# A change to a kernel

A Trainium2 kernel in raw Bass. Each change is traced through the code before it is run; then its result is given, and at the end why.

## The inputs

The reference program's inputs, by name, type and shape:

~~~text
x: float32 [2, 64, 64, 128]
L0_conv_w_in: float32 [512, 128]
L0_conv_conv_w: float32 [256, 1, 3, 3]
L0_conv_conv_b: float32 [256]
L0_conv_x_proj_w: float32 [4, 40, 256]
L0_conv_dt_w: float32 [4, 256, 8]
L0_conv_dt_b: float32 [4, 256]
L0_conv_A_logs: float32 [1024, 16]
L0_conv_Ds: float32 [1024]
L0_conv_ln_w: float32 [256]
L0_conv_ln_b: float32 [256]
L0_conv_w_out: float32 [128, 256]
L1_conv_W_exp: float32 [256, 128]
L1_conv_b_exp: float32 [256]
L1_conv_W_con: float32 [128, 128]
L1_conv_b_con: float32 [128]
L2_attn_W_qkv: float32 [384, 128]
L2_attn_W_out: float32 [128, 128]
L2_attn_b_out: float32 [128]
L2_attn_gn_w: float32 [128]
L2_attn_gn_b: float32 [128]
L2_ffn_sigma: float32 [16]
L2_ffn_phi: float32 [4096, 16]
L2_ffn_M_u: float32 [4, 3, 128, 128]
L2_ffn_M_phi_plus: float32 [4, 16, 128, 128]
L2_ffn_M_phi_minus: float32 [4, 16, 128, 128]
L2_ffn_log_weights: float32 [4]
L2_ffn_gumbel: float32 [4]
L3_attn_W1: float32 [256, 16]
L3_attn_b1: float32 [16]
L3_attn_w2: float32 [16, 1]
L3_attn_b2: float32 [1]
L3_ffn_router_w: float32 [128, 8]
L3_ffn_router_b: float32 [8]
L3_ffn_expert_w: float32 [8, 128, 128]
L3_ffn_expert_b: float32 [8, 128]
~~~

## The kernel

This version passes the check below. Parts that the changes do not touch are left out, as marked.

~~~python
from contextlib import ExitStack
import concourse.bass as bass
from concourse import mybir
F32 = mybir.dt.float32
BF16 = mybir.dt.bfloat16
R32 = mybir.dt.float32r
ACT = mybir.ActivationFunctionType
ALU = mybir.AluOpType
AX_X = mybir.AxisListType.X
P = 128
B = 2
HH = WW = 64
L = HH * WW
N = B * L
CH = 512
NC = N // CH
CB = L // CH
ROWS = CH // WW
PAD = WW + 2
FREE = 2
LAST = 1
# ... lines 22 to 36 left out
    return bass.AP(tensor=ap.tensor, offset=ap.offset, ap=[a[0], [0, n]] + a[1:])
def inside(ap, n):
    return bass.AP(tensor=ap.tensor, offset=ap.offset, ap=[list(x) for x in ap.ap] + [[0, n]])
# ... lines 40 to 43 left out
    def sb(self, name, shape, dt=F32):
        return self.ctx.enter_context(self.nc.sbuf_tensor(name, shape, dt))
    def ps(self, name, shape, dt=F32):
        return self.ctx.enter_context(self.nc.psum_tensor(name, shape, dt))
    def sem(self, name):
        self.sems.append(self.nc.alloc_semaphore(name))
        return self.sems[-1]
# ... lines 51 to 54 left out
                def _(pool):
                    for s in self.sems:
                        pool.sem_clear(s)
            for s in self.sems:
                self.nc.release_semaphore(s)
class Steps:
    def __init__(self, eng, sem, base=0):
        self.eng, self.sem, self.base, self.n = eng, sem, base, 0
    def __call__(self, ins):
        self.n += 1
        ins.then_inc(self.sem, 1)
        self.eng.wait_ge(self.sem, self.base + self.n)
# ... lines 67 to 72 left out
            def _(sp):
                for q in range(4):
                    w = N // 4
                    sp.dma_start(xt[:, q * w:(q + 1) * w], x_cm[:, q * w:(q + 1) * w]).then_inc(x_loaded, 16)
                sp.wait_ge(x_loaded, 64)
def group_stats(nc, xt, cm, gscale, gshift, name):
    with ExitStack() as ctx:
# ... lines 80 to 88 left out
        step = p.sem(name + "_step")
# ... lines 90 to 114 left out
            def _(pe):
                pe.wait_ge(moments_ready, 1)
                pe.matmul(pg[:, 0:2 * B], cm("gmat"), ex[:, :, :].rearrange("p b s -> p (b s)"),
                          start=True, stop=True).then_inc(group_ready, 1)
            @block.scalar
            def _(act):
                act.wait_ge(var_ready, 1)
                act.activation(std[:, :], var[:, :], ACT.Sqrt, bias=cm("eps")).then_inc(std_ready, 1)
def conv_branch(nc, b, xt, cm, wa, gscale, gshift, xc):
    with ExitStack() as ctx:
# ... lines 125 to 140 left out
        with nc.Block() as block:
            @block.gpsimd
            def _(pool):
                pool.memset(pad[:, :, :, :], 0.0).then_inc(pad_zeroed, 1)
            @block.vector
            def _(dve):
# ... lines 147 to 154 left out
                    dve.tensor_scalar(diag[:, tap, :], cm("ident"), wa("conv_w", tap), None, ALU.mult).then_inc(diag_ready, 1)
                for c in range(CB):
# ... lines 157 to 162 left out
                    for tap in range(9):
                        dy, dx = divmod(tap, 3)
                        some = pad[:, 1, c * ROWS + dy:(c + 1) * ROWS + dy, dx:dx + WW]
# ... lines 166 to 196 left out
            def _(act):
                act.preload_act_table(ACT.Silu)
                act.wait_ge(pad_zeroed, 1)
                def put(c):
                    act.wait_ge(xi_ready, c + 1)
                    for half in range(2):
                        ins = act.activation(pad[:, half, c * ROWS + 1:(c + 1) * ROWS + 1, 1:1 + WW],
# ... lines 204 to 218 left out
def selective_scan(nc, b, cm, wa, xproj, dtw, xc, y, bcd):
    with ExitStack() as ctx:
# ... lines 221 to 273 left out
        def piece(t_x, k, c, half=None):
            c = c if k < 2 else c * -1 + (CB - 1)
            some = bass.ds(c * ROWS, ROWS)
# ... lines 277 to 297 left out
        with nc.Block() as block:
# ... lines 299 to 356 left out
            def _(act):
# ... lines 358 to 392 left out
                def save(n, k, t):
                    last = CH - 1 if k < 2 else 0
                    act.wait_ge(scanned, t * H2 + (2 * n + 2 + LAST * 2))
                    act.activation(state[:, k % 2, :, n:n + 1], h[H_AT[n]][:, :, last:last + 1],
                                   ACT.Copy).then_inc(state_saved, 1)
                def put_y(k, c, t):
                    act.wait_ge(y_summed, t * H2 + (H2 + 2 * HR))
                    act.activation(piece(y, k, c), grid(ps_y[:, :, :]), ACT.Copy).then_inc(y_added, 1)
                def work(k, c, t, s, before, after):
                    act.wait_ge(delta_ready, t + (1 + LAST))
                    for n in range(NS):
                        for half in range(2):
                            act.wait_ge(scanned, t * H2 + (2 * n + half + 1))
                            act.activation(da[half][:, :], delta[s][:, half, :], ACT.Exp,
                                           scale=neg_a[:, k, half, n:n + 1]).then_inc(da_ready, 1)
# ... lines 408 to 421 left out
            def _(dve):
# ... lines 423 to 454 left out
                def scale_b(n, t, s):
# ... lines 456 to 458 left out
                    if not (isinstance(t, int) and t == 0 and n < NR):
                        dve.wait_ge(scanned, t * H2 + (2 * (n - NR + 1) + 2 * LAST))
# ... lines 461 to 491 left out
            def _(pool):
                pool.memset(state[:, :, :, :], 0.0).then_inc(state_reset, 1)
                def prepare(n, k, c, t, s):
                    if n == 10:
                        pool.wait_ge(delta_ready, t + (1 + LAST))
                        pool.tensor_tensor(grid(u[s][:, :, :]), grid(delta[s][:, :, :]), piece(xc, k, c),
                                           ALU.mult).then_inc(u_ready, 1)
                def scale_b(n, t, s):
# ... lines 500 to 504 left out
                    if not (isinstance(t, int) and t == 0 and n < NR):
                        pool.wait_ge(scanned, t * H2 + (2 * (n - NR + 1) + 2 * LAST))
# ... lines 507 to 555 left out
def gated_output(nc, b, xt, cm, wa, gscale, gshift, y, z):
# ... lines 557 to 565 left out
            def _(dve):
                dve.sem_inc(z_mul, FREE)
                with dve.Fori(0, CB // 2) as i:
                    for s in range(2):
                        t = 2 * i + s
                        dve.wait_ge(z_mul, t + 1)
                        dve.tensor_scalar(xn[s][:, :], xt[:, bass.ds(t * CH + b * L, CH)], gscale[:, b:b + 1],
                                          gshift[:, b:b + 1], ALU.mult, ALU.add).then_inc(xn_ready, 1)
            @block.tensor
            def _(pe):
                pe.sem_inc(z_ready, FREE)
                with pe.Fori(0, CB // 2) as i:
                    for s in range(2):
                        t = 2 * i + s
                        pe.wait_ge(xn_ready, t + 1)
                        pe.wait_ge(z_ready, t + 1)
                        for half in range(2):
                            mm = pe.matmul(psz[s][:, half, :], wa("win", (2 + half) * P, P), xn[s][:, :],
                                           start=True, stop=True)
                        mm.then_inc(z_mul, 1)
            @block.scalar
            def _(act):
                act.preload_act_table(ACT.Silu)
                with act.Fori(0, CB // 2) as i:
                    for s in range(2):
                        t = 2 * i + s
                        act.wait_ge(z_mul, t + (1 + FREE))
                        act.activation(z[:, :, bass.ds(t * CH, CH)], psz[s][:, :, :], ACT.Silu).then_inc(z_ready, 1)
    with ExitStack() as ctx:
# ... lines 595 to 612 left out
        with nc.Block() as block:
# ... lines 614 to 637 left out
            def _(act):
                act.preload_act_table_set(LN_SET)
                with act.Fori(0, CB // 2) as i:
                    for s in range(2):
                        t = 2 * i + s
                        act.wait_ge(d_ready, t + 1)
                        act.activation(sq[s][:, :, :], d[s][:, :, :], ACT.Square).then_inc(sq_ready, 1)
                    for s in range(2):
                        t = 2 * i + s
                        act.wait_ge(var_ready, t + 1)
                        act.activation(lv[s][:, :], psv[s][:, :], ACT.Ln, bias=cm("eps")).then_inc(ln_ready, 1)
                        act.wait_ge(ln_ready, t + 1)
                        act.activation(lv[s][:, :], lv[s][:, :], ACT.Exp, scale=-0.5).then_inc(rstd_ready, 1)
            @block.vector
            def _(dve):
                with dve.Fori(0, CB // 2) as i:
# ... lines 654 to 658 left out
                    for s in range(2):
# ... lines 660 to 665 left out
                        for half in range(2):
                            ins = dve.scalar_tensor_tensor(d[s][:, half, :], d[s][:, half, :], wa("ln_b", half),
                                                           z[:, half, bass.ds(t * CH, CH)], ALU.add, ALU.mult)
                        ins.then_inc(gated, 1)
# ... lines 670 to 674 left out
def ema_gate(nc, xt, cm, wb, gscale, gshift):
    with ExitStack() as ctx:
# ... lines 677 to 696 left out
        with nc.Block() as block:
# ... lines 698 to 762 left out
            def _(act):
                act.wait_ge(const_step, 1)
                for b in range(B):
                    with act.Fori(0, CB // 2) as i:
                        for s in range(2):
                            c = 2 * i + s
                            act.wait_ge(expanded, c + (b * CB + 1 + FREE))
                            act.activation(gate[:, b, :, bass.ds(c * ROWS, ROWS)].rearrange("p w h -> p h w"),
                                           psg[s][:, :].rearrange("p (h w) -> p h w", w=WW), ACT.Identity,
                                           bias=b01[:, :], scale=0.1).then_inc(gate_ready, 1)
                act.preload_act_table(ACT.Sigmoid)
                for b in range(B):
                    act.wait_ge(averaged, b + 1)
                    row = gate[:, b].rearrange("p w h -> p (w h)")
                    with act.Fori(0, CB) as c:
                        part = row[:, bass.ds(c * CH, CH)]
                        act.activation(part, part, ACT.Sigmoid).then_inc(sig_ready, 1)
def layer_norm(nc, xt, cm, u, name):
    G = 4
    with ExitStack() as ctx:
# ... lines 783 to 795 left out
        with nc.Block() as block:
            @block.tensor
            def _(pe):
                with pe.Fori(0, NC // G) as i:
                    for s in range(G):
                        t = i * G + s
                        pe.matmul(psm[s][:, :], cm("ones128"), xt[:, bass.ds(t * CH, CH)],
                                  start=True, stop=True).then_inc(mean_ready, 1)
                    for s in range(G):
                        t = i * G + s
                        pe.wait_ge(sq_ready, t + 1)
                        pe.matmul(psv[s][:, :], cm("ones128"), sq[s][:, :],
                                  start=True, stop=True).then_inc(var_ready, 1)
            @block.scalar
            def _(act):
                act.preload_act_table_set(LN_SET)
                with act.Fori(0, NC // G) as i:
                    for s in range(G):
                        t = i * G + s
                        act.wait_ge(d_ready, t + 1)
                        act.activation(sq[s][:, :], d[s][:, :], ACT.Square).then_inc(sq_ready, 1)
                    for s in range(G):
                        t = i * G + s
                        act.wait_ge(var_ready, t + 1)
                        act.activation(lv[s][:, :], psv[s][:, :], ACT.Ln, bias=cm("eps")).then_inc(ln_ready, 1)
                        act.wait_ge(ln_ready, t + 1)
                        act.activation(lv[s][:, :], lv[s][:, :], ACT.Exp, scale=-0.5).then_inc(rstd_ready, 1)
            @block.vector
            def _(dve):
                dve.sem_inc(u_ready, LAST)
                with dve.Fori(0, NC // G) as i:
                    dve.wait_ge(u_ready, i * G + LAST)
# ... lines 828 to 837 left out
def linear_attention(nc, xt, cm, wc, u):
    H, DH = 4, 32
    J = CH // P
    with ExitStack() as ctx:
# ... lines 842 to 849 left out
        with ExitStack() as inner:
# ... lines 851 to 853 left out
            uf = [p2.sb(f"uf{s}", [P, CH]) for s in range(2)]
# ... lines 855 to 887 left out
            with nc.Block() as block:
                @block.tensor
                def _(pe):
                    pe.sem_inc(k_copied, FREE)
                    pe.sem_inc(vt_ready, LAST)
                    pe.sem_inc(q_shifted, LAST)
                    pe.sem_inc(kt_ready, LAST)
                    pe.sem_inc(ctx_added, LAST)
                    pe.sem_inc(qt_ready, LAST)
# ... lines 897 to 902 left out
                    with pe.Fori(0, NC // 2) as i:
                        for s in range(2):
# ... lines 905 to 919 left out
                            pe.wait_ge(kt_ready, t + (1 + LAST))
                            pe.wait_ge(vt_ready, t + (1 + LAST))
# ... lines 922 to 933 left out
                def _(act):
# ... lines 935 to 937 left out
                    with act.Fori(0, NC // 2) as i:
                        for s in range(2):
                            t = 2 * i + s
                            act.wait_ge(k_mul, t + 1)
                            act.activation(k_flat[:, bass.ds(t * CH, CH)], psk[s][:, :], ACT.Copy).then_inc(k_copied, 1)
                    act.wait_ge(nmax_ready, 1)
                    act.wait_ge(k_copied, NC + FREE)
                    for b in range(B):
                        with act.Fori(0, CB // 2) as i:
                            for s in range(2):
# ... lines 948 to 950 left out
                                act.wait_ge(q_shifted, t + (1 + LAST))
                                act.activation(q1[:, :, :], q1[:, :, :], ACT.Exp).then_inc(q_exp, 1)
                                act.wait_ge(kt_mul, t + 1)
                                act.activation(kt[:, :, :], ps_kt[:, :, :], ACT.Copy).then_inc(kt_ready, 1)
                                act.wait_ge(qt_mul, t + (1 + LAST))
                                act.activation(q_flat[:, bass.ds(t * CH, CH)], ps_qt[:, :], ACT.Copy,
                                               scale=DH ** -0.5).then_inc(qt_ready, 1)
                @block.vector
                def _(dve):
# ... lines 960 to 969 left out
                    dve.wait_ge(kmax_ready, NC)
# ... lines 971 to 975 left out
                    dve.sem_inc(qt_mul, LAST)
                    dve.sem_inc(ctx_mul, LAST)
                    for b in range(B):
                        with dve.Fori(0, CB // 2) as i:
                            for s in range(2):
                                t = 2 * i + (s + b * CB)
                                dve.wait_ge(vq_mul, t + 1)
                                dve.tensor_copy(uf[s][:, :], u[:, bass.ds(t * CH, CH)]).then_inc(uf_ready, 1)
# ... lines 984 to 996 left out
                                dve.wait_ge(ctx_mul, t + (1 + LAST))
# ... lines 998 to 1000 left out
        with ExitStack() as inner:
# ... lines 1002 to 1013 left out
            step = p2.sem("m_step")
# ... lines 1015 to 1018 left out
            o_ready = p2.sem("o_ready")
# ... lines 1020 to 1027 left out
            with nc.Block() as block:
                @block.vector
                def _(dve):
                    link = Steps(dve, step)
                    link(dve.reciprocal(kinv[:, :], ctxs[:, :, P]))
                    for b in range(B):
                        ins = dve.scalar_tensor_tensor(ctxs[:, b, 0:P], ctxs[:, b, 0:P], kinv[:, b:b + 1], cm("heads"),
                                                       ALU.mult, ALU.mult)
                    ins.then_inc(ctx_ready, 1)
                    dve.wait_ge(m_mul, 1)
                    dve.tensor_copy(m_out[:, :, :], ps_m[:, :, :]).then_inc(m_ready, 1)
                    with dve.Fori(0, NC) as t:
                        dve.wait_ge(o_ready, t + (1 + FREE))
                        dve.bn_stats(stats[:, bass.ds(t, 1), :].rearrange("p a s -> p (a s)"),
                                     u[:, bass.ds(t * CH, CH)]).then_inc(stats_ready, 1)
                    dve.wait_ge(stats_ready, NC)
# ... lines 1044 to 1062 left out
                def _(pe):
# ... lines 1064 to 1068 left out
                    pe.sem_inc(o_ready, FREE)
                    for b in range(B):
                        with pe.Fori(0, CB // 2) as i:
                            for s in range(2):
                                t = 2 * i + (s + b * CB)
                                pe.wait_ge(o_ready, t + 1)
# ... lines 1075 to 1081 left out
                def _(act):
                    with act.Fori(0, NC // 2) as i:
                        for s in range(2):
                            t = 2 * i + s
                            act.wait_ge(o_mul, t + 1)
                            act.activation(u[:, bass.ds(t * CH, CH)], ps_o[s][:, :], ACT.Identity,
                                           bias=wc("b_out", 0)).then_inc(o_ready, 1)
# ... lines 1089 to 1091 left out
                    for b in range(B):
                        with act.Fori(0, CB) as c:
                            part = u[:, bass.ds(c * CH + b * L, CH)]
                            act.activation(part, part, ACT.Identity, scale=sc[:, b:b + 1],
                                           bias=sh[:, b:b + 1]).then_inc(o_scaled, 1)
def spectral_ffn(nc, xt, cm, wd, d, at):
# ... lines 1098 to 1103 left out
    with ExitStack() as ctx:
# ... lines 1105 to 1116 left out
        with ExitStack() as inner:
# ... lines 1118 to 1133 left out
            step = p2.sem("w_step")
# ... lines 1135 to 1139 left out
            with nc.Block() as block:
                @block.sync
                def _(sp):
# ... lines 1143 to 1145 left out
                    for i in range(S4):
                        if i >= 2:
                            sp.wait_ge(step, MIXED + 2 * (i - 1))
# ... lines 1149 to 1155 left out
                def _(pe):
                    pe.wait_ge(phi_loaded, 32)
                    taps = phi_sb[:, :].rearrange("j (x s k) -> j s x k", s=2, k=K)
                    for m in range(8):
                        kind, past, part = m // 4, m // 2 % 2, m % 2
                        if m >= 4:
                            pe.wait_ge(table_copied, m - 3)
                        pe.matmul(ps_f[m % 4][:, :], ft("table", past * P, P)[0:32, :],
                                  taps[:, kind, part * 32:(part + 1) * 32, :],
                                  start=True, stop=True).then_inc(table_mul, 1)
                @block.scalar
                def _(act):
                    act.activation(sig[:, :], wd("sigma", 0, K), ACT.Sqrt).then_inc(root, 1)
                    act.wait_ge(root, 1)
                    act.activation(sig[:, :], sig[:, :], ACT.Sqrt).then_inc(root, 1)
                    for m in range(8):
                        act.wait_ge(table_mul, m + 1)
                        kind, at_x = m // 4, m % 4 * 32
                        act.activation(tbl[:, kind, :].rearrange("p (g x k) -> p g x k", g=4, k=4)[:, :, at_x:at_x + 32, :],
                                       ps_f[m % 4][:, :].rearrange("p (x g k) -> p g x k", g=4, k=4),
                                       ACT.Copy).then_inc(table_copied, 1)
                    act.wait_ge(shifted, 1)
                    act.activation(small[:, 1, :], small[:, 0, :], ACT.Exp).then_inc(expd, 1)
                @block.vector
                def _(dve):
# ... lines 1181 to 1224 left out
                    for par in range(2):
                        part = msel[:, par, :].rearrange("p (k e) -> p k e", k=K)
# ... lines 1227 to 1232 left out
                    for r in range(2):
                        part, scaled = (some.rearrange("p (c j) -> p c j", j=4)
# ... lines 1235 to 1238 left out
        with ExitStack() as inner:
# ... lines 1240 to 1254 left out
            with nc.Block() as block:
# ... lines 1256 to 1281 left out
                def _(pe):
# ... lines 1283 to 1297 left out
                    def expand(b, m):
                        v = NM * b + m
                        pe.wait_ge(tok_copied, v + 1)
                        if m == 8:
                            pe.wait_ge(x_copied, NX * b + 15)
                            pe.matmul(ps_x[0][:, 0:2, :].rearrange("p i w -> p (i w)"), tok[v % 2][0:31, 0, :],
                                      ft("late")[0:31, :], start=True, stop=True).then_inc(x_mul, 1)
# ... lines 1305 to 1329 left out
                def _(act):
                    for b in range(B):
                        for m in range(NM):
                            v = NM * b + m
                            act.wait_ge(turned, v + 1)
                            if v >= 2:
                                act.wait_ge(x_mul, NX * b + 2 * m - 2 if m >= 2 else NX * b - 1 + m)
                            rows, some = (P, 4) if m < 8 else (31, 1)
                            act.activation(tok[v % 2][0:rows, 0:some, :], ps_t[v % 2][0:rows, 0:some, :],
                                           ACT.Copy).then_inc(tok_copied, 1)
        early.close()
        with ExitStack() as inner:
# ... lines 1342 to 1357 left out
            o_stored = p2.sem("s_o_stored")
# ... lines 1359 to 1370 left out
            with nc.Block() as block:
                @block.sync
                def _(sp):
                    def fetch(w, n):
                        kind, q = n // 4, n % 4
                        if n >= 4 or not isinstance(w, int) or w > 0:
                            sp.wait_ge(phi_split, UN * w + (n - 3))
                        run = table[kind, bass.ds(w * 4, 1), (2 * q * RB + 1) * 4:(2 * q * RB + 1 + RB) * 4]
                        sp.dma_start(phi_in[q][:, :, :].rearrange("p (f r) k -> p f (r k)", f=2),
                                     bass.AP(tensor=run.tensor, offset=run.offset,
                                             ap=[[4, RB], [2 * TB, 2], [TB, 2], [1, RB * 4]])).then_inc(phi_loaded[q], 16)
                    def store(w):
                        sp.wait_ge(o_copied, w + (1 + FREE))
                        sp.dma_start(spectrum[bass.ds(w, 1)].rearrange("o p n -> (o p) n"),
                                     slot(w)[:, 0:CH]).then_inc(o_stored, 16)
                    for n in range(UN):
                        fetch(0, n)
                    with sp.Fori(1, NW) as w:
                        for n in range(UN):
                            fetch(w, n)
                        store(w - 1)
                    store(NW - 1)
                    sp.wait_ge(o_stored, 16 * NW)
# ... lines 1394 to 1432 left out
                def _(act):
                    def round_x(w, s):
                        act.activation(x_hi[s][:, :].bitcast(R32), slot(w), ACT.Copy).then_inc(x_rounded, 1)
                    def round_phi(w, n):
# ... lines 1437 to 1439 left out
                        act.activation(phi_hi[n % 4][:, :, :].bitcast(R32), phi_in[n % 4][:, :, :], ACT.Copy).then_inc(phi_rounded, 1)
                    def out(w, s):
                        act.wait_ge(convolved, UN * w + UN)
                        act.activation(slot(w)[:, 0:CH], ps_o[s][:, :], ACT.Copy).then_inc(o_copied, 1)
                    def body(w, s, last):
                        for n in range(UN):
# ... lines 1446 to 1450 left out
                            for j in range(4):
# ... lines 1452 to 1454 left out
                                act.activation(v_hi[n % 2][:, :, j, :].bitcast(R32),
                                               ps_v[j][:, :].rearrange("p (k e) -> p k e", k=4), ACT.Copy).then_inc(v_rounded, 1)
# ... lines 1457 to 1499 left out
                def _(sp):
                    pairs = spectrum.rearrange("w (f r) n -> (w f) r n", f=2)
                    for q in range(RB // 2):
                        if q >= AHEAD:
                            sp.wait_ge(inverted, 2 * ((q - AHEAD) // 4 + 1))
                        for r in range(2):
                            sp.dma_start(got[q % AHEAD][64 * r:64 * r + 64, :], pairs[:, 2 * q + r, :]).then_inc(got_loaded[q % AHEAD], 16)
# ... lines 1507 to 1522 left out
                def _(dve):
                    for g in range(RB // 8):
                        for b in range(B):
                            dve.wait_ge(inverted, 2 * g + b + 1)
                            x = xt[:, b * L:(b + 1) * L].rearrange("p (j x) -> p x j", x=P)[:, 16 * g:16 * g + 16, :]
                            dve.tensor_tensor(x, x, ps_i[(2 * g + b) % 4][:, :, :], ALU.add).then_inc(x_added, 1)
def additive_attention(nc, xt, cm, we, u):
# ... lines 1530 to 1532 left out
    SEG = 8
    ST = TI // SEG
    QG = 4
    with ExitStack() as ctx:
# ... lines 1537 to 1541 left out
        with ExitStack() as inner:
            p2 = Place(nc, inner)
            uf = [p2.sb(f"auf{s}", [P, CH]) for s in range(2)]
# ... lines 1545 to 1557 left out
            with nc.Block() as block:
                @block.vector
                def _(dve):
# ... lines 1561 to 1570 left out
                    with dve.Fori(0, NC // 2) as i:
                        for s in range(2):
                            t = 2 * i + s
                            dve.wait_ge(mul_ready, t + 1)
                            dve.tensor_copy(uf[s][:, :], u[:, bass.ds(t * CH, CH)]).then_inc(uf_ready, 1)
# ... lines 1576 to 1585 left out
                    dve.wait_ge(f_summed, NC)
                    dve.tensor_scalar(f_flat, f_flat, we("b1", 0), None, ALU.add).then_inc(f_ready, 1)
                @block.tensor
                def _(pe):
                    pe.sem_inc(t_copied, FREE)
                    with pe.Fori(0, NC // 2) as i:
                        for s in range(2):
                            t = 2 * i + s
                            pe.wait_ge(uf_ready, t + 1)
                            pe.wait_ge(t_copied, t + 1)
                            for j in range(CH // P):
                                pe.transpose(ps_t[s][:, j * P:(j + 1) * P], uf[s][:, j * P:(j + 1) * P], cm("ident"))
                            pe.matmul(ps_g[s][:, :], we("w1g", 0, P), uf[s][:, :], start=True, stop=True)
                            pe.matmul(ps_f[s][:, :], we("w1f", 0, P), uf[s][:, :], start=True, stop=True)\
                                .then_inc(mul_ready, 1)
                @block.scalar
                def _(act):
                    with act.Fori(0, NC // 2) as i:
                        for s in range(2):
                            t = 2 * i + s
                            act.wait_ge(mul_ready, t + (1 + FREE))
                            act.activation(g_flat[:, bass.ds(t * CH, CH)], ps_g[s][:, :], ACT.Copy)
                            act.activation(xtok[:, bass.ds(t * 4, 4), 0:P],
                                           ps_t[s][:, :].rearrange("p (j c) -> p j c", c=P), ACT.Copy)\
                                .then_inc(t_copied, 1)
        acc = p.sb("a_acc", [P, B * TI, P + 1])
        with ExitStack() as inner:
            p2 = Place(nc, inner)
            TH = 3
# ... lines 1615 to 1621 left out
            ps_e = p2.ps("ps_e", [P, SEG, P])
# ... lines 1623 to 1647 left out
            with nc.Block() as block:
                @block.scalar
                def _(act):
# ... lines 1651 to 1658 left out
                    def run(this, before):
                        for k in range(SEG):
                            x, _, _, m, _ = unit(this, before, k)
                            for g in range(QG):
                                some = th[(x * QG + g) % TH][:, :, 0:m * P]
                                act.wait_ge(z_ready, x * QG + (g + 1))
                                act.activation(some, some, ACT.Tanh).then_inc(tanh_ready, 1)
# ... lines 1666 to 1669 left out
                def _(pe):
                    pe.sem_inc(e_ready, FREE)
                    pe.sem_inc(et_ready, LAST)
                    pe.sem_inc(o_added, FREE)
                    def turn(this, before, k):
# ... lines 1675 to 1677 left out
                        for j in range(m):
                            mm = pe.transpose(ps_e[:, j, :], e[k % 2][:, j * P:(j + 1) * P], cm("ident"))
                        mm.then_inc(e_turned, 1)
                    def weigh(this, before, k):
                        x, _, key0, m, _ = unit(this, before, k)
                        pe.wait_ge(et_ready, x + (1 + LAST))
# ... lines 1684 to 1711 left out
                def _(dve):
# ... lines 1713 to 1716 left out
                    def add(this, k, g):
# ... lines 1718 to 1720 left out
                        for j in range(QG):
                            ins = dve.tensor_scalar(th[i % TH][:, j, 0:m * P], g_flat[:, bass.ds(key0 * P, m * P)],
                                                    f_flat[:, bass.ds(tile * QB + (QG * j + g), 1)], None, ALU.add)
                        ins.then_inc(z_ready, 1)
                    def take(this, before, k):
# ... lines 1726 to 1729 left out
                        if whole > 0:
                            ins = dve.tensor_copy(et[k % 2][:, 0:whole, :], ps_e[:, 0:whole, :])
                        if diagonal:
                            ins = dve.tensor_tensor(et[k % 2][:, whole, :], ps_e[:, whole, :], cm("later"), ALU.mult)
                        ins.then_inc(et_ready, 1)
                    def collect(this, before, k):
                        x, tile, _, _, diagonal = unit(this, before, k)
                        part = acc[:, bass.ds(tile, 1), :].rearrange("p a c -> p (a c)")
                        dve.wait_ge(o_mul, x + (1 + FREE))
                        if diagonal:
                            dve.tensor_copy(part, ps_o[k % 2][:, 0:P + 1]).then_inc(o_added, 1)
                        else:
                            dve.wait_ge(o_added, x + FREE)
                            dve.tensor_tensor(part, part, ps_o[k % 2][:, 0:P + 1], ALU.add).then_inc(o_added, 1)
# ... lines 1744 to 1757 left out
        with ExitStack() as inner:
# ... lines 1759 to 1766 left out
            with nc.Block() as block:
                @block.vector
                def _(dve):
                    link = Steps(dve, den_step)
                    link(dve.tensor_scalar(rden[:, :], acc[:, :, P], 1e-10, None, ALU.add))
                    link(dve.reciprocal(rden[:, :], rden[:, :]))
                    with dve.Fori(0, NC // 2) as i:
                        for s in range(2):
                            t = 2 * i + s
                            part = rden[:, bass.ds(t * 4, 4)]
                            dve.tensor_tensor(wn[s][:, :, :], acc[:, bass.ds(t * 4, 4), 0:P], inside(part, P),
                                              ALU.mult).then_inc(wn_ready, 1)
                        for s in range(2):
                            t = 2 * i + s
                            dve.wait_ge(x_mul, t + 1)
                            x = xt[:, bass.ds(t * CH, CH)]
                            dve.tensor_tensor(x, x, ps_x[s][:, :], ALU.add).then_inc(x_added, 1)
                @block.tensor
                def _(pe):
                    with pe.Fori(0, NC // 2) as i:
                        for s in range(2):
                            t = 2 * i + s
                            pe.wait_ge(wn_ready, t + 1)
                            for j in range(CH // P):
                                mm = pe.transpose(ps_x[s][:, j * P:(j + 1) * P], wn[s][:, j, :], cm("ident"))
# ... lines 1792 to 1797 stand in the diff
        wt = p.sb("wt", [P, T, E])
        with ExitStack() as inner:
            p2 = Place(nc, inner)
            hot = p2.sb("f_hot", [P, T, E])
            hot2 = p2.sb("f_hot2", [P, T, E])
            sc = p2.sb("f_sc", [P, T, E])
            m1 = p2.sb("f_m1", [P, T])
            m2 = p2.sb("f_m2", [P, T])
            mx = p2.sb("f_mx", [P, T])
            uf = [p2.sb(f"fuf{s}", [P, CH]) for s in range(2)]
            ps_l = [p2.ps(f"ps_l{s}", [P, J, E]) for s in range(2)]
            uf_ready = p2.sem("f_uf_ready")
            l_mul = p2.sem("l_mul")
            l_ready = p2.sem("l_ready")
            step = p2.sem("f_step")
            shifted = p2.sem("f_shifted")
            expd = p2.sem("f_expd")
            rb = wf("router_b", 0, E)
            with nc.Block() as block:
                @block.scalar
                def _(act):
                    act.wait_ge(shifted, 1)
                    act.activation(lg[:, :, :], lg[:, :, :], ACT.Exp).then_inc(expd, 1)
                @block.tensor
                def _(pe):
                    with pe.Fori(0, NC // 2) as i:
                        for s in range(2):
                            t = 2 * i + s
                            pe.wait_ge(uf_ready, t + 1)
                            for j in range(J):
                                mm = pe.matmul(ps_l[s][:, j, :], uf[s][:, j * P:(j + 1) * P], wf("router", 0, E),
                                               start=True, stop=True)
                            mm.then_inc(l_mul, 1)
                @block.vector
                def _(dve):
                    with dve.Fori(0, NC // 2) as i:
                        for s in range(2):
                            t = 2 * i + s
                            dve.tensor_copy(uf[s][:, :], u[:, bass.ds(t * CH, CH)]).then_inc(uf_ready, 1)
                        for s in range(2):
                            t = 2 * i + s
                            dve.wait_ge(l_mul, t + 1)
                            dve.tensor_tensor(lg[:, bass.ds(t * J, J), :], ps_l[s][:, :, :], halves(rb, J),
                                              ALU.add).then_inc(l_ready, 1)
                    dve.wait_ge(l_ready, NC)
                    link = Steps(dve, step)
                    link(dve.tensor_reduce(mx[:, :], lg[:, :, :], AX_X, ALU.max))
                    dve.tensor_tensor(lg[:, :, :], lg[:, :, :], inside(mx[:, :], E), ALU.subtract).then_inc(shifted, 1)
# ... lines 1846 to 1848 left out
                    link(dve.tensor_tensor(lg[:, :, :], lg[:, :, :], inside(mx[:, :], E), ALU.mult))
                    link(dve.tensor_copy(wt[:, :, :], lg[:, :, :]))
                    for m, one in ((m1, hot), (m2, hot2)):
                        link(dve.tensor_reduce(m[:, :], wt[:, :, :], AX_X, ALU.max))
                        link(dve.tensor_tensor(sc[:, :, :], wt[:, :, :], inside(m[:, :], E), ALU.is_ge))
                        link(dve.tensor_tensor(sc[:, :, :], sc[:, :, :], halves(cm("rank8"), T), ALU.mult))
                        link(dve.tensor_reduce(mx[:, :], sc[:, :, :], AX_X, ALU.max))
                        link(dve.tensor_tensor(one[:, :, :], sc[:, :, :], inside(mx[:, :], E), ALU.is_equal))
                        if m is m1:
                            link(dve.scalar_tensor_tensor(wt[:, :, :], one[:, :, :], -2.0, wt[:, :, :],
                                                          ALU.mult, ALU.add))
                    link(dve.tensor_tensor(mx[:, :], m1[:, :], m2[:, :], ALU.add))
                    link(dve.reciprocal(mx[:, :], mx[:, :]))
                    link(dve.tensor_tensor(hot[:, :, :], hot[:, :, :], hot2[:, :, :], ALU.add))
                    link(dve.tensor_tensor(wt[:, :, :], hot[:, :, :], lg[:, :, :], ALU.mult))
                    link(dve.tensor_tensor(wt[:, :, :], wt[:, :, :], inside(mx[:, :], E), ALU.mult))
        with ExitStack() as inner:
            p2 = Place(nc, inner)
            uf = [p2.sb(f"guf{s}", [P, CH]) for s in range(2)]
            xf = [p2.sb(f"gxf{s}", [P, CH]) for s in range(2)]
            w1 = [p2.sb(f"gw{s}", [P, J, E]) for s in range(2)]
# ... lines 1870 to 1875 stand in the diff
            fixed = p2.sem("g_fixed")
            w_mul = p2.sem("gw_mul")
            w_copied = p2.sem("gw_copied")
            r_mul = p2.sem("gr_mul")
# ... lines 1880 to 1964 stand in the diff
    for name, a in parts:
        at[name] = (n, a.shape[1])
        n += a.shape[1]
    return np.ascontiguousarray(np.concatenate([a for _, a in parts], axis=1)), at
def getter(tensor, at):
    def get(name, i=None, n=1):
        o, w = at[name]
        return tensor[:, o:o + w] if i is None else tensor[:, o + i:o + i + n]
    return get
def constants():
    import numpy as np
    f = np.float32
    i = np.arange(P)
    parts = [
        ("ident", np.eye(P, dtype=f)),
        ("gmat", ((i[:, None] // 4) == (i[None, :] // 4)).astype(f) / 4),
        ("ones128", np.full((P, P), 1 / 128, f)),
        ("ones256", np.full((P, P), 1 / 256, f)),
        ("heads", ((i[:, None] // 32) == (i[None, :] // 32)).astype(f)),
        ("later", (i[None, :] > i[:, None]).astype(f)),
# ... lines 1985 to 1990 left out
def transforms():
# ... lines 1992 to 2003 left out
    late = np.zeros((P, 64))
    late[0:31] = forward[1:32]
# ... lines 2006 to 2022 left out
    return pack([("forward", blocks.reshape(P, 256).astype(f)), ("late", late.astype(f)),
# ... lines 2024 to 2026 left out
def layouts(a):
# ... lines 2028 to 2062 left out
    w1, eight = a["L3_attn_W1"], 8
    we, we_at = pack(columns(
        w1f=np.repeat(w1[:P], eight, axis=1), w1g=np.repeat(w1[P:], eight, axis=1),
# ... lines 2066 to 2068 left out
    wf, wf_at = pack(columns(
        router=a["L3_ffn_router_w"], router_b=every(a["L3_ffn_router_b"]),
        expert_w=a["L3_ffn_expert_w"].transpose(1, 0, 2).reshape(P, 8 * P),
        expert_b=np.concatenate([a["L3_ffn_expert_b"], np.zeros((P - 8, P), np.float32)]),
    ))
    dft, dft_at = transforms()
    more = {"wc": wc, "wd": wd, "we": we, "wf": wf, "phi": a["L2_ffn_phi"].reshape(32, -1), "dft": dft,
# ... lines 2076 to 2082 left out
    return arrays, {"common": cmn_at, "wa": wa_at, "wb": wb_at, "wc": wc_at, "wd": wd_at, "we": we_at, "wf": wf_at, "dft": dft_at}
# ... lines 2084 to 2089 left out
            def _(sp):
                for tile, array in pairs:
                    sp.dma_start(tile, array).then_inc(loaded, 16)
                sp.wait_ge(loaded, 16 * len(pairs))
# ... lines 2094 to 2117 left out
def build(nc, d, at, out):
    with ExitStack() as top:
        p = Place(nc, top)
        cmt = p.sb("common_sb", list(d["common"].shape))
        cm = getter(cmt, at["common"])
# ... lines 2123 to 2125 left out
        xt = p.sb("xt", [P, N])
# ... lines 2127 to 2129 left out
            load(nc, [(tile[:, :], d[name]) for name, tile in tiles.items()], "_".join(names))
# ... lines 2131 to 2141 left out
        with ExitStack() as stage:
            w = weights(Place(nc, stage), ("we", "wf"))
# ... lines 2144 to 2147 left out
            expert_ffn(nc, xt, cm, w["wf"], u, out)
# ... lines 2149 to 2160 left out
~~~

## The check

Each version is built for the chip and then run in the instruction-level simulator with its race detector on. The run must end, and the outputs must be finite and agree with the reference within bounds. A version can fail by a data race, a semaphore race, a deadlock, NaN or inf, wrong values, a read of memory that it has not written, or a refusal by the build. The simulator fills memory that was never written with NaN and refuses most reads of bytes that still belong to an earlier tile.

## Change 1, to the kernel above

~~~diff
--- before.py
+++ after.py
@@ -1792,6 +1792,7 @@
                             mm.then_inc(x_mul, 1)
 def expert_ffn(nc, xt, cm, wf, u, out):
     E, J, T = 8, CH // P, N // P
+    EV = 5
     with ExitStack() as ctx:
         p = Place(nc, ctx)
         lg = p.sb("lg", [P, T, E])
@@ -1870,6 +1871,8 @@
             wts = [p2.sb(f"gwt{s}", [E, CH]) for s in range(2)]
             xr = [p2.sb(f"gxr{s}", [P, J, P]) for s in range(2)]
             o = [p2.sb(f"go{s}", [P, J, P]) for s in range(2)]
+            late = [p2.sb(f"glate{s}", [P, E - EV, P]) for s in range(2)]
+            part = p2.sb("gpart", [P, P])
             ps_e = [p2.ps(f"ps_e{s}", [P, 2, CH]) for s in range(2)]
             ps_w = p2.ps("ps_w", [E, CH])
             ps_r = [p2.ps(f"ps_r{s}", [P, J, P]) for s in range(2)]
@@ -1880,85 +1883,134 @@
             r_copied = p2.sem("gr_copied")
             e_mul = p2.sem("ge_mul")
             e_used = p2.sem("ge_used")
+            e_scaled = p2.sem("ge_scaled")
             step = p2.sem("g_step")
+            late_step = p2.sem("g_late_step")
+            o_ready = p2.sem("go_ready")
             o_stored = [p2.sem(f"go_stored{s}") for s in range(2)]
-            o_ready = p2.sem("go_ready")
+            def expert(x, e):
+                return ps_e[x % 2][:, e // 4, e % 4 * P:(e % 4 + 1) * P]
             with nc.Block() as block:
                 @block.tensor
                 def _(pe):
-                    pe.sem_inc(e_used, FREE)
-                    pe.sem_inc(w_copied, LAST)
-                    with pe.Fori(0, NC // 2) as i:
-                        for s in range(2):
-                            t = 2 * i + s
-                            pe.wait_ge(fixed, 3 * t + 3)
-                            pe.wait_ge(w_copied, t + 1)
-                            for j in range(J):
-                                mm = pe.transpose(ps_w[:, j * P:(j + 1) * P], w1[s][:, j, :], cm("ident"))
-                            mm.then_inc(w_mul, 1)
-                            pe.wait_ge(w_copied, t + (1 + LAST))
-                            for j in range(J):
-                                some = slice(j * P, (j + 1) * P)
-                                pe.matmul(ps_r[s][:, j, :], xf[s][:, some], cm("ident"), start=True, stop=False)
-                                mm = pe.matmul(ps_r[s][:, j, :], wts[s][:, some], wf("expert_b", 0, P)[0:E, :],
-                                               start=False, stop=True)
-                            mm.then_inc(r_mul, 1)
-                            for j in range(J):
-                                pe.wait_ge(e_used, t * J + (j + 1))
-                                for h in range(2):
-                                    mm = pe.matmul(ps_e[j % 2][:, h, :], uf[s][:, j * P:(j + 1) * P],
-                                                   wf("expert_w", h * CH, CH), start=True, stop=True)
-                                mm.then_inc(e_mul, 1)
+                    def turn_weights(t):
+                        pe.wait_ge(fixed, 3 * t + 3)
+                        if t:
+                            pe.wait_ge(w_copied, t)
+                        for j in range(J):
+                            mm = pe.transpose(ps_w[:, j * P:(j + 1) * P], w1[t % 2][:, j, :], cm("ident"))
+                        mm.then_inc(w_mul, 1)
+                    def residual(t):
+                        pe.wait_ge(w_copied, t + 1)
+                        if t >= 2:
+                            pe.wait_ge(r_copied, t - 1)
+                        for j in range(J):
+                            some = slice(j * P, (j + 1) * P)
+                            pe.matmul(ps_r[t % 2][:, j, :], xf[t % 2][:, some], cm("ident"), start=True, stop=False)
+                            mm = pe.matmul(ps_r[t % 2][:, j, :], wts[t % 2][:, some], wf("expert_b", 0, P)[0:E, :],
+                                           start=False, stop=True)
+                        mm.then_inc(r_mul, 1)
+                    def experts(t, j):
+                        x = t * J + j
+                        if x >= 2:
+                            pe.wait_ge(e_used, x - 1)
+                            pe.wait_ge(e_scaled, x - 1)
+                        for h in (1, 0):
+                            mm = pe.matmul(ps_e[x % 2][:, h, :], uf[t % 2][:, j * P:(j + 1) * P],
+                                           wf("expert_w", h * CH, CH), start=True, stop=True)
+                        mm.then_inc(e_mul, 1)
+                    turn_weights(0)
+                    residual(0)
+                    for t in range(NC):
+                        experts(t, 0)
+                        experts(t, 1)
+                        if t + 1 < NC:
+                            turn_weights(t + 1)
+                        experts(t, 2)
+                        experts(t, 3)
+                        if t + 1 < NC:
+                            residual(t + 1)
                 @block.scalar
                 def _(act):
-                    act.sem_inc(e_mul, FREE * J)
-                    act.sem_inc(r_mul, FREE)
-                    with act.Fori(0, NC // 2) as i:
-                        for s in range(2):
-                            t = 2 * i + s
-                            act.wait_ge(e_mul, t * J + J)
-                            act.wait_ge(r_mul, t + 1)
-                            act.activation(uf[s][:, :], u[:, bass.ds(t * CH, CH)], ACT.Copy).then_inc(fixed, 1)
-                            act.activation(xf[s][:, :], xt[:, bass.ds(t * CH, CH)], ACT.Copy).then_inc(fixed, 1)
-                            act.wait_ge(o_ready, t + 1)
-                            act.activation(w1[s][:, :, :], wt[:, bass.ds(t * J, J), :], ACT.Copy).then_inc(fixed, 1)
-                            act.wait_ge(w_mul, t + 1)
-                            act.activation(wts[s][:, :], ps_w[:, :], ACT.Copy).then_inc(w_copied, 1)
-                            act.wait_ge(r_mul, t + (1 + FREE))
-                            act.activation(xr[s][:, :, :], ps_r[s][:, :, :], ACT.Copy).then_inc(r_copied, 1)
+                    def fetch(t):
+                        if t >= 2:
+                            act.wait_ge(e_mul, (t - 1) * J)
+                            act.wait_ge(r_mul, t - 1)
+                            act.wait_ge(e_used, (t - 1) * J)
+                        act.activation(uf[t % 2][:, :], u[:, t * CH:(t + 1) * CH], ACT.Copy).then_inc(fixed, 1)
+                        act.activation(xf[t % 2][:, :], xt[:, t * CH:(t + 1) * CH], ACT.Copy).then_inc(fixed, 1)
+                        act.activation(w1[t % 2][:, :, :], wt[:, t * J:(t + 1) * J, :], ACT.Copy).then_inc(fixed, 1)
+                    def copy_weights(t):
+                        act.wait_ge(w_mul, t + 1)
+                        if t >= 2:
+                            act.wait_ge(r_mul, t - 1)
+                        act.activation(wts[t % 2][:, :], ps_w[:, :], ACT.Copy).then_inc(w_copied, 1)
+                    def copy_residual(t):
+                        act.wait_ge(r_mul, t + 1)
+                        if t >= 2:
+                            act.wait_ge(e_used, (t - 1) * J)
+                        act.activation(xr[t % 2][:, :, :], ps_r[t % 2][:, :, :], ACT.Copy).then_inc(r_copied, 1)
+                    def scale(t, j):
+                        x = t * J + j
+                        act.wait_ge(fixed, 3 * t + 3)
+                        act.wait_ge(e_mul, x + 1)
+                        if x >= 2:
+                            act.wait_ge(o_ready, x - 1)
+                        for e in range(EV, E):
+                            ins = act.activation(late[x % 2][:, e - EV, :], expert(x, e), ACT.Copy, scale=w1[t % 2][:, j, e:e + 1])
+                        ins.then_inc(e_scaled, 1)
+                    fetch(0)
+                    copy_weights(0)
+                    copy_residual(0)
+                    for t in range(NC):
+                        scale(t, 0)
+                        if t + 1 < NC:
+                            fetch(t + 1)
+                        scale(t, 1)
+                        if t + 1 < NC:
+                            copy_weights(t + 1)
+                        scale(t, 2)
+                        scale(t, 3)
+                        if t + 1 < NC:
+                            copy_residual(t + 1)
                 @block.vector
                 def _(dve):
-                    dve.sem_inc(o_ready, FREE)
-                    for s in range(2):
-                        dve.sem_inc(o_stored[s], 16)
-                    with dve.Fori(0, NC // 2) as i:
-                        for s in range(2):
-                            t = 2 * i + s
-                            dve.wait_ge(r_copied, t + 1)
-                            dve.wait_ge(o_stored[s], i * 16 + 16)
-                            for j in range(J):
-                                dve.wait_ge(e_mul, t * J + (j + 1 + FREE * J))
-                                link = Steps(dve, step, (t * J + j) * (E - 1))
-                                for e in range(E):
-                                    ins = dve.scalar_tensor_tensor(
-                                        o[s][:, j, :], ps_e[j % 2][:, e // 4, (e % 4) * P:(e % 4 + 1) * P],
-                                                    w1[s][:, j, e:e + 1], xr[s][:, j, :] if e == 0 else o[s][:, j, :],
-                                        ALU.mult, ALU.add)
-                                    if e < E - 1:
-                                        link(ins)
-                                ins.then_inc(e_used, 1)
-                            dve.wait_ge(e_used, t * J + (J + FREE))
-                            dve.sem_inc(o_ready, 1)
+                    for t in range(NC):
+                        dve.wait_ge(r_copied, t + 1)
+                        dve.wait_ge(fixed, 3 * t + 3)
+                        if t >= 2:
+                            dve.wait_ge(o_stored[t % 2], 16 * (t // 2))
+                        for j in range(J):
+                            x = t * J + j
+                            dve.wait_ge(e_mul, x + 1)
+                            link = Steps(dve, step, x * (EV - 1))
+                            for e in range(EV):
+                                ins = dve.scalar_tensor_tensor(o[t % 2][:, j, :], expert(x, e), w1[t % 2][:, j, e:e + 1],
+                                                               xr[t % 2][:, j, :] if e == 0 else o[t % 2][:, j, :],
+                                                               ALU.mult, ALU.add)
+                                if e < EV - 1:
+                                    link(ins)
+                            ins.then_inc(e_used, 1)
+                @block.gpsimd
+                def _(pool):
+                    for x in range(NC * J):
+                        t, j = x // J, x % J
+                        link = Steps(pool, late_step, x * 2)
+                        pool.wait_ge(e_scaled, x + 1)
+                        if x:
+                            pool.wait_ge(o_ready, x)
+                        link(pool.tensor_tensor(part[:, :], late[x % 2][:, 0, :], late[x % 2][:, 1, :], ALU.add))
+                        link(pool.tensor_tensor(part[:, :], part[:, :], late[x % 2][:, 2, :], ALU.add))
+                        pool.wait_ge(e_used, x + 1)
+                        pool.tensor_tensor(o[t % 2][:, j, :], o[t % 2][:, j, :], part[:, :], ALU.add).then_inc(o_ready, 1)
                 @block.sync
                 def _(sp):
-                    with sp.Fori(0, NC // 2) as i:
-                        for s in range(2):
-                            t = 2 * i + s
-                            sp.wait_ge(o_ready, t + (1 + FREE))
-                            sp.dma_start(out[bass.ds(t * CH, CH), :].rearrange("(j p) c -> p j c", p=P),
-                                         o[s][:, :, :]).then_inc(o_stored[s], 16)
+                    for t in range(NC):
+                        sp.wait_ge(o_ready, (t + 1) * J)
+                        sp.dma_start(out[t * CH:(t + 1) * CH, :].rearrange("(j p) c -> p j c", p=P),
+                                     o[t % 2][:, :, :]).then_inc(o_stored[t % 2], 16)
                     for s in range(2):
-                        sp.wait_ge(o_stored[s], 16 * (NC // 2) + 16)
+                        sp.wait_ge(o_stored[s], 16 * (NC // 2))
 def pack(parts):
     import numpy as np
     at, n = {}, 0
~~~

### Trace

1. Hunks, in order.
   - `EV = 5` is added, which sets the expert split.
   - SBUF `late[2]` [P,3,P] and `part` [P,P] are added.
   - Semaphores `e_scaled` and `late_step` are added, and `o_ready` is moved.
   - `expert(x, e)` picks bank `e // 4` of `ps_e[x % 2]`.
   - PE is unrolled, with `turn_weights`, `residual`, `experts`. The seeds on `e_used` and `w_copied` are gone.
   - ACT gets `fetch`, `copy_weights`, `copy_residual`, and the new `scale` for experts 5..7.
   - DVE handles experts 0..4.
   - Pool adds the late sum into `o` and increments `o_ready`.
   - SP is unrolled and its final wait loses 16.

2. Sizes. N = 8192, NC = 16, J = 4, so x runs 0..63. PSUM: `ps_e` is 2 × 4 KiB = 4 banks, `ps_w` 1, `ps_r` 2, which makes 7 of 8. SBUF grows by 2·3·128·4 + 512 = 3584 bytes per partition. The total cannot be formed from the printed lines.

3. Start. PE waits `fixed` ≥ 3. ACT `fetch(0)` gives exactly 3 with no wait. PE's transposes set `w_mul` to 1, `copy_weights(0)` sets `w_copied` to 1, `residual(0)` sets `r_mul` to 1, and `copy_residual(0)` sets `r_copied` to 1. No seed is needed, because every guard is under `if t >= 2`, `if x >= 2`, `if t` or `if x`.

4. Does any engine wait in a circle?
   - At t=0, PE issues x=0 and 1, then `turn_weights(1)` needs `fixed` ≥ 6. ACT gives that in `fetch(1)`, after `scale(0,0)`, which needs only `e_mul` ≥ 1.
   - x=2 needs `e_used` and `e_scaled` ≥ 1. `scale(0,2)` needs `o_ready` ≥ 1, which Pool gives from `e_scaled` ≥ 1 and `e_used` ≥ 1.
   - `copy_residual(1)` needs `r_mul` ≥ 2. PE reaches that after x=3, which needs both counters ≥ 2.
   - Middle trip t=5: `fetch(6)` needs `e_mul` ≥ 20, `r_mul` ≥ 5 and `e_used` ≥ 20, all from tiles 0..4.
   - DVE at t=6 needs `o_stored[0]` ≥ 48, from stores 0, 2 and 4.
   - Last trip t=15: `o_stored[1]` ≥ 112 comes from stores 1 to 13. Final values are 128 = `16 * (NC // 2)`. No cycle appears.

5. Is `w1` overwritten early? `fetch(t)` writes slot t%2 after `e_used` ≥ 4(t-1), so DVE is done with tile t-2. `r_mul` ≥ t-1 puts PE past `turn_weights(t-2)`. ACT's own scale reads of that slot precede the write on the same queue, which the Trainium skill's PSUM page describes as strict FIFO. ACT's read of its own fresh `w1` is closed by `act.wait_ge(fixed, 3 * t + 3)`.

6. `uf` and `xf`: PE's last `uf` read of tile t-2 is covered by `e_mul` ≥ 4(t-1), and `xf` by `r_mul` ≥ t-1. PE reads the new ones after `fixed` ≥ 3t+3 in `turn_weights(t)`, which precedes both users. `wts` is rewritten after `r_mul` ≥ t-1. `ps_w` is rewritten after `w_copied` ≥ t. `ps_r` has `r_copied` ≥ t-1. `xr` has `e_used` ≥ 4(t-1). All close.

7. `late[x % 2]` is rewritten after `o_ready` ≥ x-1, so Pool has finished x-2. Pool reads it after `e_scaled` ≥ x+1, and the third activation carrying the increment completes after the first two. `part` is rewritten only after `o_ready` ≥ x. Links on `late_step` end at 2x+2, matching base `x * 2`. DVE's `step` takes 4 per x, matching `x * (EV - 1)`.

8. Is `o` ordered between DVE and Pool? Pool's last add follows `pool.wait_ge(e_used, x + 1)`, and that increment sits on DVE's e=4 instruction. SP waits `o_ready` ≥ 4(t+1), now incremented by Pool alone. A later DVE write of the slot waits for its store. At most one store per `o_stored` semaphore is in flight, so no foreign increment can meet a wait.

9. Operand legality. Pool touches only `o`, `part` and `late`, all SBUF. ACT writes fp32 SBUF from PSUM with a [P,1] scale, which ACTIVATE takes as a pointer operand. Whether the builder restricts `ACT.Copy` with such a scale is not printed. Each expert is written in full by PE before the reads.

10. PE against the readers of `ps_e`. x=2 rewrites both banks of `ps_e[0]` after `e_used` ≥ 1 and `e_scaled` ≥ 1, so both x=0 readers are done. The order `for h in (1, 0)` changes nothing for readers, since `e_mul` is on the last matmul.

11. Can the two readers of `ps_e` meet in one bank? With e // 4, experts 0..3 are in bank 0 and 4..7 in bank 1. DVE takes 0..4 and ACT takes 5..7. So DVE's e=4 reads columns 0..127 of bank 1, while ACT reads columns 128..511 of the same bank, over all 128 partitions. The columns are disjoint, but the bank and quadrants are the same.

12. Which line orders them? For x, ACT waits `fixed`, `e_mul` ≥ x+1 and `o_ready` ≥ x-1. DVE waits `e_mul` ≥ x+1 and its own `step` links. DVE never waits `e_scaled`, and ACT's `scale` never waits `e_used` for x. Pool joins the two only after both reads. Nothing orders the e=4 read against ACT's three.

13. Could timing keep them apart? ACT starts bank 1 at once, while DVE reaches it after four linked operations, so an undelayed ACT may be finished. But `fetch(t + 1)` puts two 512-column copies before `scale(t, 1)`, and `copy_weights` delays `scale(t, 2)`. ACT's reads then slide into DVE's e=4. The Trainium skill's PSUM page says ScalarE and VectorE reads of one bank and quadrant collide even at disjoint columns, raise an error and mostly return wrong data. The old code had only DVE reading `ps_e`.

14. Weighing. Semaphore counts and values close. An open access pair is DVE's expert 4 against ACT's experts 5..7 in bank 1 of `ps_e[x % 2]`, unordered on every x. The forecast is a PSUM bank conflict reported as a race. The remaining doubt is whether the detector counts two reads. If it does not, the version should pass.

Verdict before the run: it fails with a data race (chance of passing: 36 in 100).

### Result

The version failed with a data race.

~~~text
PsumBankConflict: PSUM bank conflict (core 0): DVE READ(ps_e0) and the earlier Activation READ(ps_e0) both use PSUM bank 1, partitions 0-31, and nothing orders them: the earlier instruction is Activation instruction #6395 and engine DVE is only synchronized with Activation instructions through #6392.
Prior Instruction I-46239 : ACT Activation out=[dt.float32@glate0_set+256:[[384, 128], [1, 128]]] in=[dt.float32@ps_e0_set+896:[[1024, 128], [1, 128]], 0, dt.float32@gw0_set+7:[[32, 128], [1, 1]], 0] func=ActivationFunctionType.Copy  update:S[ge_scaled]++1
Current Instruction I-46805 : DVE TensorScalarPtr wait:S[g_step]>=4 out=[dt.float32@go0_set:[[512, 128], [1, 128]]] in=[dt.float32@ps_e0_set+512:[[1024, 128], [1, 128]], dt.float32@gw0_set+4:[[32, 128], [1, 1]], dt.float32@go0_set:[[512, 128], [1, 128]]] op0=AluOpType.mult reverse0=False op1=AluOpType.add reverse1=False apply_transpose=False is_tensor_scalar_addr=False is_scalar_tensor_tensor=True is_tensor_tensor_scan=False negate_second_output=False  update:S[ge_used]++1
~~~

## Trying a fix

Steps 11 and 12 found it. DVE waits g_step >= 4, so its read at ps_e0+512 is expert 4 of x=0; Activation #6395 at +896 is expert 7. The split at `EV = 5` shares bank 1, so expert 4 needs a wait on `e_scaled`; experts 0 to 3 do not.

~~~diff
--- before.py
+++ after.py
@@ -1986,4 +1986,6 @@
                             link = Steps(dve, step, x * (EV - 1))
                             for e in range(EV):
+                                if e == EV - 1:
+                                    dve.wait_ge(e_scaled, x + 1)
                                 ins = dve.scalar_tensor_tensor(o[t % 2][:, j, :], expert(x, e), w1[t % 2][:, j, e:e + 1],
                                                                xr[t % 2][:, j, :] if e == 0 else o[t % 2][:, j, :],
~~~

All three ACT reads of bank 1 now end before DVE reads expert 4, and PE's rewrite already waits for both. The new risk is a circle: `scale` for x needs `o_ready` only to x-1, and the ACT steps before it need `e_used` at most to 4t, so DVE's x is never required. `e_scaled` rises only on ACT, in order. No count or space changes. A second fault hidden by the first remains possible but looks unlikely. Chance of passing: 90 in 100.

The patched version passed the check.

The run confirms that the added wait removes the conflict and brings no deadlock; the patched version was not run on a chip. The patch cures the fault and keeps the 5 and 3 split. It gives up the overlap of DVE's expert 4 with ACT's three reads for the same x. Used in place of the patch's wait, an ACT wait on `e_used` ≥ x + 1 before those reads would also order the pair, at the cost of more overlap; with both waits, DVE and ACT would each wait for the other.

## Why change 1 failed

The deciding rule is on the Trainium skill's PSUM page: two engines on one bank and quadrant must be ordered, even for two reads of disjoint columns. Before the change DVE was the sole reader of `ps_e`, and `e_mul` and `e_used` ordered it with PE. That page measures an error and mostly wrong data for overlapping reads on trn2, so on a chip the run can end that way when they overlap.

The trace in hindsight. The forecast of the trace was right, and steps 11 and 12 decided it.

Step 5 is thin: "strict FIFO" gives queue order, and the wait on `o_ready` before `fetch(t + 1)` reaches only x = 4t - 2. In the failing version the last `scale` read of the old `w1` slot, at x = 4t - 1, therefore rests on that order alone. The message does not concern it. In the patched version `fetch(t + 1)` also gets this order through DVE: its wait for `e_used` ≥ 4t now implies `e_scaled` ≥ 4t.

Step 13's delays were not needed, since the pair was reported at x = 0, before `fetch(1)`. The result settles the doubt in step 14: the detector counts two reads. Step 2's total and step 9's scale operand rested on left-out or unprinted facts, and the build accepted both.

To carry over. When a change splits the reading of one PSUM tile between ScalarE and VectorE, map each engine's columns to 2 KiB banks and look for a wait, or a chain of waits through other engines, that orders any two accesses sharing a bank and quadrant, reads included.
